# Extra TensorE matmuls between the routing phase and the expert loop of the fused two-layer kernel

A Trainium2 kernel in raw Bass, reviewed for correctness before it was run.

## The reference

~~~python
import numpy as np
import jax
import jax.numpy as jnp
def _softmax(x, axis=-1):
    return jax.nn.softmax(x, axis=axis)
def _gelu(x):
    return jax.nn.gelu(x, approximate=True)
def _silu(x):
    return jax.nn.silu(x)
def _sigmoid(x):
    return jax.nn.sigmoid(x)
def _layernorm(x, axis=-1, eps=1e-05):
    m = jnp.mean(x, axis=axis, keepdims=True)
    v = jnp.var(x, axis=axis, keepdims=True)
    return (x - m) / jnp.sqrt(v + eps)
def _scatter_add(tgt, idx, src, axis=0):
    return tgt.at[idx].add(src)
def _segment_sum(src, seg, n):
    return jax.ops.segment_sum(src, seg, n)
kernel_name = 'mk_seq_preln_d2_jaxref_r8_30d22e'
def setup_inputs(seed: int=0):
    np.random.seed(seed)
    _w = jnp.asarray
    def _L0_attn_setup():
        import jax, jax.numpy as jnp
        import numpy as np
        B, L, D, H, K = (8, 256, 128, 16, 31)
        D_CONV = D // H
        EPS = 1e-06
        key = jax.random.key(seed)
        ks = jax.random.split(key, 5)
        return {'x': jax.random.normal(ks[0], (B, L, D), dtype=jnp.float32), 'W_pe': jax.random.normal(ks[1], (D_CONV, 2 * K), dtype=jnp.float32) * 0.1, 'b_pe': jnp.zeros((2 * K,), dtype=jnp.float32), 'stt_energy': jnp.ones((1, H, 1, K), dtype=jnp.float32) + 0.02 * jax.random.normal(ks[2], (1, H, 1, K), dtype=jnp.float32), 'W_fc': jax.random.normal(ks[3], (D, D), dtype=jnp.float32) / jnp.sqrt(jnp.float32(D)), 'gamma': jnp.ones((D,), dtype=jnp.float32), 'beta': jnp.zeros((D,), dtype=jnp.float32)}
    _L0_attn_in = _L0_attn_setup()
    def _L0_ffn_setup():
        import jax, jax.numpy as jnp
        import numpy as np
        BLOCK = 16
        _GRID = jnp.array([0.0, 0.5, 1.0, 1.5, 2.0, 3.0, 4.0, 6.0], dtype=jnp.float32)
        _MID = jnp.array([0.25, 0.75, 1.25, 1.75, 2.5, 3.5, 5.0], dtype=jnp.float32)
        def fp4_quant_dequant(x):
            shape = x.shape
            xb = x.reshape(shape[:-1] + (shape[-1] // BLOCK, BLOCK))
            scale = jnp.max(jnp.abs(xb), axis=-1, keepdims=True) / 6.0
            scale = jnp.maximum(scale, jnp.float32(1e-12))
            xn = xb / scale
            idx = jnp.searchsorted(_MID, jnp.abs(xn))
            q = _GRID[idx] * jnp.sign(xn) * scale
            return q.reshape(shape)
        def fp4_linear(x, w):
            xq = fp4_quant_dequant(x)
            wq = fp4_quant_dequant(w)
            return jnp.einsum('bsk,nk->bsn', xq, wq)
        key = jax.random.key(seed)
        k1, k2, k3, k4 = jax.random.split(key, 4)
        H, I = (128, 352)
        x = jax.random.normal(k1, (4, 512, H), dtype=jnp.float32)
        w_gate = jax.random.normal(k2, (I, H), dtype=jnp.float32) * 0.02
        w_up = jax.random.normal(k3, (I, H), dtype=jnp.float32) * 0.02
        w_down = jax.random.normal(k4, (H, I), dtype=jnp.float32) * 0.02
        return {'x': x, 'w_gate': w_gate, 'w_up': w_up, 'w_down': w_down}
    _L0_ffn_in = _L0_ffn_setup()
    def _L1_attn_setup():
        import jax, jax.numpy as jnp
        import numpy as np
        DIM = 128
        HEADS = 16
        HD = DIM // HEADS
        HID = 4 * DIM
        TPF = 1374
        LR = 0.1
        NS_ITERS = 5
        TTT_STEPS = 2
        B, S = (2, 4)
        SN = S * TPF
        def _newton_schulz(G, iters=NS_ITERS):
            a, b, c = (3.4445, -4.775, 2.0315)
            X = G / (jnp.linalg.norm(G) + 1e-07)
            transposed = G.shape[0] > G.shape[1]
            if transposed:
                X = X.T
            for _ in range(iters):
                A = X @ X.T
                X = a * X + (b * A + c * (A @ A)) @ X
            return X.T if transposed else X
        def _muon_update(p, g):
            return p - LR * _newton_schulz(g)
        key = jax.random.key(seed)
        ks = jax.random.split(key, 8)
        inp = {'x': jax.random.normal(ks[0], (B, SN, DIM), jnp.float32), 'qkv_w': jax.random.normal(ks[1], (DIM, 3 * DIM), jnp.float32) * DIM ** (-0.5), 'qkv_b': jnp.zeros((3 * DIM,), jnp.float32), 'qn_scale': jnp.ones((HD,), jnp.float32), 'qn_bias': jnp.zeros((HD,), jnp.float32), 'kn_scale': jnp.ones((HD,), jnp.float32), 'kn_bias': jnp.zeros((HD,), jnp.float32), 'ttt_gate': jax.random.normal(ks[2], (DIM, HID), jnp.float32) * DIM ** (-0.5), 'ttt_val': jax.random.normal(ks[3], (DIM, HID), jnp.float32) * DIM ** (-0.5), 'ttt_proj': jax.random.normal(ks[4], (HID, DIM), jnp.float32) * HID ** (-0.5), 'proj_w': jax.random.normal(ks[5], (DIM, DIM), jnp.float32) * DIM ** (-0.5), 'proj_b': jnp.zeros((DIM,), jnp.float32)}
        return inp
    _L1_attn_in = _L1_attn_setup()
    def _L1_ffn_setup():
        import jax, jax.numpy as jnp
        import numpy as np
        E = 8
        K = 2
        CF = 1.2
        D = 128
        F = 512
        B, S = (4, 128)
        key = jax.random.key(seed)
        ks = jax.random.split(key, 4)
        def init(k, shape, fan_in):
            return jax.random.normal(k, shape, jnp.float32) * (1.0 / np.sqrt(fan_in))
        return {'x': jax.random.normal(ks[0], (B, S, D), jnp.float32), 'Wg': init(ks[1], (D, E), D), 'bg': jnp.zeros((E,), jnp.float32), 'W1': init(ks[2], (E, D, F), D), 'b1': jnp.zeros((E, F), jnp.float32), 'W2': init(ks[3], (E, F, D), F), 'b2': jnp.zeros((E, D), jnp.float32)}
    _L1_ffn_in = _L1_ffn_setup()
    _d = {'L0_attn_x': _L0_attn_in['x'], 'L0_attn_W_pe': _L0_attn_in['W_pe'], 'L0_attn_b_pe': _L0_attn_in['b_pe'], 'L0_attn_stt_energy': _L0_attn_in['stt_energy'], 'L0_attn_W_fc': _L0_attn_in['W_fc'], 'L0_attn_gamma': _L0_attn_in['gamma'], 'L0_attn_beta': _L0_attn_in['beta'], 'L0_ffn_w_gate': _L0_ffn_in['w_gate'], 'L0_ffn_w_up': _L0_ffn_in['w_up'], 'L0_ffn_w_down': _L0_ffn_in['w_down'], 'L1_attn_qkv_w': _L1_attn_in['qkv_w'], 'L1_attn_qkv_b': _L1_attn_in['qkv_b'], 'L1_attn_qn_scale': _L1_attn_in['qn_scale'], 'L1_attn_qn_bias': _L1_attn_in['qn_bias'], 'L1_attn_kn_scale': _L1_attn_in['kn_scale'], 'L1_attn_kn_bias': _L1_attn_in['kn_bias'], 'L1_attn_ttt_gate': _L1_attn_in['ttt_gate'], 'L1_attn_ttt_val': _L1_attn_in['ttt_val'], 'L1_attn_ttt_proj': _L1_attn_in['ttt_proj'], 'L1_attn_proj_w': _L1_attn_in['proj_w'], 'L1_attn_proj_b': _L1_attn_in['proj_b'], 'L1_ffn_Wg': _L1_ffn_in['Wg'], 'L1_ffn_bg': _L1_ffn_in['bg'], 'L1_ffn_W1': _L1_ffn_in['W1'], 'L1_ffn_b1': _L1_ffn_in['b1'], 'L1_ffn_W2': _L1_ffn_in['W2'], 'L1_ffn_b2': _L1_ffn_in['b2']}
    _x0 = _d['L0_attn_x']
    _d['L0_attn_x'] = jax.random.normal(jax.random.fold_in(jax.random.key(seed), 1), (8, 512, 128), dtype=_x0.dtype)
    del _x0
    return _d
def reference(L0_attn_x, L0_attn_W_pe, L0_attn_b_pe, L0_attn_stt_energy, L0_attn_W_fc, L0_attn_gamma, L0_attn_beta, L0_ffn_w_gate, L0_ffn_w_up, L0_ffn_w_down, L1_attn_qkv_w, L1_attn_qkv_b, L1_attn_qn_scale, L1_attn_qn_bias, L1_attn_kn_scale, L1_attn_kn_bias, L1_attn_ttt_gate, L1_attn_ttt_val, L1_attn_ttt_proj, L1_attn_proj_w, L1_attn_proj_b, L1_ffn_Wg, L1_ffn_bg, L1_ffn_W1, L1_ffn_b1, L1_ffn_W2, L1_ffn_b2):
    def _L0_attn_ref(x, W_pe, b_pe, stt_energy, W_fc, gamma, beta):
        import jax, jax.numpy as jnp
        import numpy as np
        B, L, D, H, K = (8, 256, 128, 16, 31)
        D_CONV = D // H
        EPS = 1e-06
        b, l, d_model = x.shape
        d = d_model // H
        residual = x
        avg = jnp.cumsum(x, axis=1) / jnp.arange(1, l + 1, dtype=x.dtype)[None, :, None]
        ci = avg.reshape(b, l, H, d).transpose(0, 2, 1, 3).reshape(b * H, l, d)
        pc = ci @ W_pe + b_pe
        dyn, gate = (pc[..., :K], pc[..., K:])
        stt = jnp.broadcast_to(stt_energy, (b, H, 1, K)).reshape(b * H, 1, K)
        energy = stt + jax.nn.sigmoid(gate) * dyn
        w = jax.nn.softmax(energy, axis=-1)
        t_idx = jnp.arange(l)[:, None]
        k_idx = jnp.arange(K)[None, :]
        w = jnp.where(t_idx + k_idx - (K - 1) >= 0, w, jnp.zeros((), x.dtype))
        padded = jnp.pad(ci, ((0, 0), (K - 1, 0), (0, 0)))
        out = jnp.zeros((b * H, l, d), dtype=x.dtype)
        for kk in range(K):
            out = out + w[:, :, kk:kk + 1] * padded[:, kk:kk + l, :]
        conv_loc = out.reshape(b, H, l, d).transpose(0, 2, 1, 3).reshape(b, l, d_model)
        v = conv_loc @ W_fc.T + residual
        mu = jnp.mean(v, axis=-1, keepdims=True)
        var = jnp.var(v, axis=-1, keepdims=True)
        v = (v - mu) / jnp.sqrt(var + EPS) * gamma + beta
        return v
    def _L0_ffn_ref(x, w_gate, w_up, w_down):
        import jax, jax.numpy as jnp
        import numpy as np
        BLOCK = 16
        _GRID = jnp.array([0.0, 0.5, 1.0, 1.5, 2.0, 3.0, 4.0, 6.0], dtype=jnp.float32)
        _MID = jnp.array([0.25, 0.75, 1.25, 1.75, 2.5, 3.5, 5.0], dtype=jnp.float32)
        def fp4_quant_dequant(x):
            shape = x.shape
            xb = x.reshape(shape[:-1] + (shape[-1] // BLOCK, BLOCK))
            scale = jnp.max(jnp.abs(xb), axis=-1, keepdims=True) / 6.0
            scale = jnp.maximum(scale, jnp.float32(1e-12))
            xn = xb / scale
            idx = jnp.searchsorted(_MID, jnp.abs(xn))
            q = _GRID[idx] * jnp.sign(xn) * scale
            return q.reshape(shape)
        def fp4_linear(x, w):
            xq = fp4_quant_dequant(x)
            wq = fp4_quant_dequant(w)
            return jnp.einsum('bsk,nk->bsn', xq, wq)
        gate = fp4_linear(x, w_gate)
        y = fp4_linear(x, w_up)
        h = jax.nn.silu(gate) * y
        return fp4_linear(h, w_down)
    def _L1_attn_ref(x, qkv_w, qkv_b, qn_scale, qn_bias, kn_scale, kn_bias, ttt_gate, ttt_val, ttt_proj, proj_w, proj_b):
        import jax, jax.numpy as jnp
        import numpy as np
        DIM = 128
        HEADS = 16
        HD = DIM // HEADS
        HID = 4 * DIM
        TPF = 1374
        LR = 0.1
        NS_ITERS = 5
        TTT_STEPS = 2
        B, S = (2, 4)
        SN = S * TPF
        def _newton_schulz(G, iters=NS_ITERS):
            a, b, c = (3.4445, -4.775, 2.0315)
            X = G / (jnp.linalg.norm(G) + 1e-07)
            transposed = G.shape[0] > G.shape[1]
            if transposed:
                X = X.T
            for _ in range(iters):
                A = X @ X.T
                X = a * X + (b * A + c * (A @ A)) @ X
            return X.T if transposed else X
        def _muon_update(p, g):
            return p - LR * _newton_schulz(g)
        Bx, SNx, _ = x.shape
        qkv = x @ qkv_w + qkv_b
        q, k, v = jnp.split(qkv, 3, axis=-1)
        q = q.reshape(Bx, SNx, HEADS, HD)
        k = k.reshape(Bx, SNx, HEADS, HD)
        q = q / (jnp.linalg.norm(q, axis=-1, keepdims=True) + 1e-06) * qn_scale + qn_bias
        k = k / (jnp.linalg.norm(k, axis=-1, keepdims=True) + 1e-06) * kn_scale + kn_bias
        q_ttt = q.reshape(-1, DIM)
        k_ttt = k.reshape(-1, DIM)
        v_ttt = v.reshape(-1, DIM)
        theta = {'gate': ttt_gate, 'val': ttt_val, 'proj': ttt_proj}
        def loss_fn(p):
            h = jax.nn.swish(k_ttt @ p['gate']) * (k_ttt @ p['val'])
            pred = h @ p['proj']
            return jnp.mean((pred - v_ttt) ** 2)
        for _ in range(TTT_STEPS):
            grads = jax.grad(loss_fn)(theta)
            theta = {kk: _muon_update(theta[kk], grads[kk]) for kk in theta}
        h_q = jax.nn.swish(q_ttt @ theta['gate']) * (q_ttt @ theta['val'])
        o = h_q @ theta['proj'] @ proj_w + proj_b
        return o.reshape(Bx, SNx, DIM)
    def _L1_ffn_ref(x, Wg, bg, W1, b1, W2, b2):
        import jax, jax.numpy as jnp
        import numpy as np
        E = 8
        K = 2
        CF = 1.2
        D = 128
        F = 512
        B, S = (4, 128)
        Bx, Sx, Dx = x.shape
        T = Bx * Sx
        xt = x.reshape(T, Dx)
        logits = xt @ Wg + bg
        probs = jax.nn.softmax(logits, axis=-1)
        gate_vals, exp_idx = jax.lax.top_k(probs, K)
        gate_vals = gate_vals / jnp.sum(gate_vals, axis=-1, keepdims=True)
        capacity = int(np.ceil(CF * T * K / E))
        eidx = exp_idx.T.reshape(-1)
        gv = gate_vals.T.reshape(-1)
        oh = jax.nn.one_hot(eidx, E, dtype=jnp.int32)
        pos = jnp.sum((jnp.cumsum(oh, axis=0) - oh) * oh, axis=-1)
        keep = pos < capacity
        pos_c = jnp.where(keep, pos, capacity)
        xk = jnp.tile(xt, (K, 1))
        buf = jnp.zeros((E, capacity + 1, Dx), x.dtype)
        buf = buf.at[eidx, pos_c].add(jnp.where(keep[:, None], xk, 0.0))
        buf = buf[:, :capacity]
        h = jax.nn.gelu(jnp.einsum('ecd,edf->ecf', buf, W1) + b1[:, None, :], approximate=True)
        ye = jnp.einsum('ecf,efd->ecd', h, W2) + b2[:, None, :]
        ye = jnp.concatenate([ye, jnp.zeros((E, 1, Dx), ye.dtype)], axis=1)
        gathered = ye[eidx, pos_c] * (gv * keep.astype(gv.dtype))[:, None]
        out = jnp.sum(gathered.reshape(K, T, Dx), axis=0)
        return out.reshape(Bx, Sx, Dx)
    x = L0_attn_x
    x = x + _L0_attn_ref(_layernorm(x, axis=-1), L0_attn_W_pe, L0_attn_b_pe, L0_attn_stt_energy, L0_attn_W_fc, L0_attn_gamma, L0_attn_beta)
    x = x + _L0_ffn_ref(_layernorm(x, axis=-1), L0_ffn_w_gate, L0_ffn_w_up, L0_ffn_w_down)
    x = x + _L1_attn_ref(_layernorm(x, axis=-1), L1_attn_qkv_w, L1_attn_qkv_b, L1_attn_qn_scale, L1_attn_qn_bias, L1_attn_kn_scale, L1_attn_kn_bias, L1_attn_ttt_gate, L1_attn_ttt_val, L1_attn_ttt_proj, L1_attn_proj_w, L1_attn_proj_b)
    x = x + _L1_ffn_ref(_layernorm(x, axis=-1), L1_ffn_Wg, L1_ffn_bg, L1_ffn_W1, L1_ffn_b1, L1_ffn_W2, L1_ffn_b2)
    return x
_drawn_inputs = setup_inputs
def setup_inputs(seed=0):
    import zlib
    import numpy as np
    out = dict(_drawn_inputs(seed))
    spreads = {'L0_attn_b_pe': (0.0, 2.0),
     'L0_attn_gamma': (1.0, 0.2),
     'L0_attn_beta': (0.0, 0.1),
     'L1_attn_qkv_b': (0.0, 0.454),
     'L1_attn_qn_scale': (1.0, 0.6),
     'L1_attn_qn_bias': (0.0, 0.485),
     'L1_attn_kn_scale': (1.0, 0.6),
     'L1_attn_kn_bias': (0.0, 1.418),
     'L1_attn_proj_b': (0.0, 0.1),
     'L1_ffn_bg': (0.0, 0.1),
     'L1_ffn_b1': (0.0, 0.328),
     'L1_ffn_b2': (0.0, 0.1)}
    factors = {'L0_attn_W_pe': 27.158,
     'L0_attn_stt_energy': 28.022,
     'L0_ffn_w_gate': 4.369,
     'L0_ffn_w_up': 4.241,
     'L0_ffn_w_down': 4.431}
    for name, (base, spread) in spreads.items():
        noise = np.random.default_rng([zlib.crc32(name.encode()), seed]).standard_normal(out[name].shape)
        drawn = base * np.exp(spread * noise) if base else spread * noise
        out[name] = jnp.asarray(drawn.astype(out[name].dtype))
    for name, factor in factors.items():
        out[name] = (out[name] * factor).astype(out[name].dtype)
    return out
~~~

## The kernel before

This version passed the check below.

Parts that the change does not touch are left out, as marked.

~~~python
from contextlib import ExitStack
import numpy as np
import concourse.bass as bass
from concourse import mybir
F32 = mybir.dt.float32
I32 = mybir.dt.int32
U32 = mybir.dt.uint32
ALU = mybir.AluOpType
ACT = mybir.ActivationFunctionType
AX = mybir.AxisListType
P = 128
STOP = 99
class Signal:
    def __init__(self, sem, unit, credit):
        self.sem, self.unit, self.credit = sem, unit, credit
    def at(self, count):
        return count * self.unit + self.credit * self.unit
    def again(self, total):
        return Signal(self.sem, self.unit, self.credit + total)
def build(nc, L0_attn_x, L0_attn_W_pe, L0_attn_b_pe, L0_attn_stt_energy, L0_attn_W_fc, L0_attn_gamma,
          L0_attn_beta, L0_ffn_w_gate, L0_ffn_w_up, L0_ffn_w_down, L1_attn_qkv_w, L1_attn_qkv_b,
          L1_attn_qn_scale, L1_attn_qn_bias, L1_attn_kn_scale, L1_attn_kn_bias, L1_attn_ttt_gate,
          L1_attn_ttt_val, L1_attn_ttt_proj, L1_attn_proj_w, L1_attn_proj_b, L1_ffn_Wg, L1_ffn_bg,
          L1_ffn_W1, L1_ffn_b1, L1_ffn_W2, L1_ffn_b2, out):
    NB, L, D = L0_attn_x.shape
    T = NB * L
    NT = T // P
    TPB = L // P
    K = L0_attn_stt_energy.shape[-1]
    H = L0_attn_stt_energy.shape[1]
    HD = D // H
    HG = 4
    KP = 32
    GP = HG * KP
    NG = H // HG
    PAD = K - 1
    LN_EPS, GN_EPS = 1e-5, 1e-6
    with ExitStack() as ctx:
        def sb(name, *shape, dt=F32):
            return ctx.enter_context(nc.sbuf_tensor(name, list(shape), dt))
        def signal(name, unit=1, credit=0):
            s = Signal(ctx.enter_context(nc.semaphore(name)), unit, credit)
# ... lines 43 to 46 left out
        banks = ctx.enter_context(nc.psum_tensor("banks", [P, 8, 512], F32))
        bank = [banks[:, i, :] for i in range(8)]
        X = sb("X", P, NT, D)
        XN = sb("XN", P, NT, D)
# ... lines 51 to 99 left out
        N_FIRST = 4
        block = ctx.enter_context(nc.Block())
        n_consts = [0]
        BL = 32
        NBL = L // BL
        WIN = 2 * BL
        GW = NBL * WIN
        FIRST_TAP = BL - PAD
# ... lines 108 to 113 left out
        NBAND = 3
# ... lines 115 to 137 left out
        TURN, DYN, GATE, FCB, ACC = 0, (1, 4), (2, 5), 3, (6, 7)
        WQB = (1, 2, 4)
        band_dram = nc.dram_tensor("band_scratch", (NB * NG * P * GW,), F32, kind="Internal").ap()
        X_PARTS = ((0, 2), (2, 5), (5, NB))
        FIRST_TILES = X_PARTS[0][1] * TPB
# ... lines 143 to 178 left out
        FI = L0_ffn_w_gate.shape[0]
        FC = -(-FI // P)
        FP = FC * P
        QN = TPB * FI
        HB = view(0, NT, FI)
# ... lines 184 to 215 left out
        SMALL = 2.0 ** 22
# ... lines 217 to 220 left out
        HID = L1_attn_ttt_gate.shape[1]
        HC = HID // P
        NH2 = 2 * H
        QK = view(0, NT, 2 * D)
        NE = L1_ffn_W1.shape[0]
        VN = view(2 * T // P * D, NT, D + NE)
        VN_END = 2 * T // P * D + NT * (D + NE)
        SQ = view(VN_END, NT, 2 * D)
# ... lines 229 to 247 left out
        assert o5 <= 30000, o5
        w_qkv = sb("w_qkv", P, 3 * D + NE)
        b_qkv = sb("b_qkv", P, 3 * D + NE)
        w_router = w_qkv[:, 3 * D:]
        router_sums = band_turned.again(NB * NG)
        router_made = conv_mm.again(NB * NG)
# ... lines 254 to 258 left out
        k_dram = nc.dram_tensor("k_scratch", (NB, P, L), F32, kind="Internal").ap()
        kT_dram = nc.dram_tensor("kT_scratch", (NB, D, L), F32, kind="Internal").ap()
        qT_dram = nc.dram_tensor("qT_scratch", (NB, D, L), F32, kind="Internal").ap()
# ... lines 262 to 283 left out
        STEPS = 2
        LR = 0.1
        NS_A, NS_B, NS_C, NS_ITERS = 3.4445, -4.775, 2.0315, 5
        GRAD_SCALE = 2.0 / (T * D)
        NORM_EPS = 1e-7 / GRAD_SCALE
# ... lines 289 to 304 left out
        GR = view(o7 + 2 * HID, 3, HID)
        GT = view(o7 + 5 * HID, 3, HC, P)
# ... lines 307 to 311 left out
        NS_K = NS_B / (2 * NS_C)
        NS_E = NS_A - NS_B * NS_B / (4 * NS_C)
        kI = sb("kI", P, P)
        eI = sb("eI", P, P)
        MAT_ORDER = (1, 2, 0)
# ... lines 317 to 328 left out
        PW = sb("PW", P, HC, D + NE)
        quarter = banks[:, 6:8, :].rearrange("p b (h c) -> p (b h) c", h=2)
        qT_l = view(0, 2, L)
        FRING = 3
# ... lines 333 to 343 left out
        FF = L1_ffn_W1.shape[2]
        TOPK = 2
        ROUTE_PREFIX = 15
        CAP = -(-(12 * T * TOPK) // (10 * NE))
        FCH = FF // P
        CT = -(-CAP // P)
        CL = CAP - (CT - 1) * P
        CQ = -(-CAP // 3)
        QS = [(i * L, min(L, CAP - i * L)) for i in range(3)]
        ROW_ORDER = [(q, c) for q in range(3) for c in range(FCH)]
# ... lines 354 to 356 left out
        NEK = TOPK * NE
# ... lines 358 to 361 left out
        REGION = NE * CAP
        ROWS = TOPK * REGION
        RW = D + 3
        FR, ZR = 19, 15
# ... lines 366 to 368 left out
        XR = view(17000, NT, RW)
        o9 = 17000 + NT * RW
        RS, CS, PS = 7, 12, 5
        GL = view(o9, TPB, NE)
        o9 += TPB * NE
        NA = TOPK * NT
        LG, PR, PR2, EQ, CO = (view(o9 + i * NT * NE, NT, NE) for i in range(5))
        o9 += 5 * NT * NE
        OHK = view(o9, NT, NEK)
# ... lines 378 to 385 left out
        ROW = view(o9, 12, NT)
# ... lines 387 to 393 left out
        gates_apart = signal("gates_apart")
        put_at = sb("put_at", P, NA, dt=U32)
        buf_dram = nc.dram_tensor("expert_in_scratch", (ROWS, RW), F32, kind="Internal").ap()
        out_rows_dram = out.rearrange("b t d -> (b t) d")
# ... lines 398 to 402 left out
        N_FILLED = 6 + REGION // (P * FR) + 1
        fill_made = signal("fill_made")
        rt_made = signal("rt_made")
        filled = band_in[2].again(HG * NB)
        scattered = signal("scattered", 16)
        o10 = 0
        W1_l = view(o10, 2, FF)
# ... lines 410 to 430 left out
        NQ = 4
# ... lines 432 to 434 left out
        PIECES = [(4 * q, min(4 * q + 4, CT)) for q in range(3)]
        bn_load = [qT_saved[s].again(NB // 2) for s in range(2)]
        yo_put = [signal(f"yo_put{s}", 16) for s in range(3)]
        YO_BASE, ISSUED = (1, 1, 0), (TPB, TPB, CT - 2 * TPB)
# ... lines 439 to 441 left out
        YO_FIRST = 1
# ... lines 443 to 457 left out
        CHAIN_OF = {0: 1, 1: 2}
        STEPS_BEFORE = {0: 0, 1: 11}
        lot_steps = [22]
        LOTS = [(0, 28), (0, 16), (28, 32), (16, 32), (0, 24), (24, 32)]
# ... lines 462 to 555 left out
        WQ = w_tmp[:, 0, :].rearrange("p (a b) -> p a b", b=P)
# ... lines 557 to 660 left out
        X_SHAPE, H_SHAPE = (TPB, D // 16), (TPB, FI // 16)
# ... lines 662 to 671 left out
        XB = X[:].rearrange("p (b c) d -> p b (c d)", b=NB)
        XNB = XN[:].rearrange("p (b c) d -> p b (c d)", b=NB)
        @block.sync
        def _(sp):
# ... lines 676 to 688 left out
            def later_consts():
                const(w_qkv[:, 0:3 * D], L1_attn_qkv_w)
                const(b_qkv[:, 0:3 * D], L1_attn_qkv_b.partition_broadcast(P))
                for t, v in ((q_scale, L1_attn_qn_scale), (q_bias, L1_attn_qn_bias), (k_scale, L1_attn_kn_scale), (k_bias, L1_attn_kn_bias)):
# ... lines 693 to 803 left out
            store_x(NQ - 1)
            sp.wait_ge(scattered.sem, scattered.at(NA))
            for q, (c0, c1) in enumerate(PIECES):
                for k, dst in ((0, bn_l), (1, b2_l)):
# ... lines 808 to 821 left out
        def _(pool):
# ... lines 823 to 1001 left out
            def scatter(a):
                pool.indirect_dma_start(
                    out=buf_dram, out_offset=bass.IndirectOffsetOnAxis(ap=put_at[:, a:a + 1], axis=0),
                    in_=XR[:, a // TOPK, :], in_offset=None, bounds_check=last_row, oob_is_err=False).then_inc(scattered.sem, scattered.unit)
            pool.wait_ge(filled.sem, filled.at(N_FILLED))
            GA = TPB * TOPK
# ... lines 1008 to 1334 left out
        def _(pe):
# ... lines 1336 to 1495 left out
            for i in range(NB + 4):
                if i < NB:
                    pe.wait_ge(xT5_ready.sem, xT5_ready.at(i + 1))
                    for j in range(TPB):
                        if j == TPB - 1 and i + 1 < NB:
                            xT5_transposes(i + 1)
                        if i:
                            pe.wait_ge(v_biased.sem, v_biased.at((i - 1) * TPB + j + 1))
                        nc.tensor.matmul(bank[2 + j][:, 0:3 * D + NE], xT5[:, i % 2, j * P:(j + 1) * P], w_qkv[:], start=True, stop=True).then_inc(qkv_mm.sem, qkv_mm.unit)
                if 3 <= i < NB + 3:
                    turn_kq(i - 3)
# ... lines 1507 to 1510 left out
            pe.wait_ge(qT_ready.sem, qT_ready.at(NB))
            def mm(out_, lhsT, rhs, start=True, stop=True):
                return nc.tensor.matmul(out_, lhsT, rhs, start=start, stop=stop)
            for r in range(STEPS):
                def slot(c):
                    return (c // TPB) % 2, c % TPB
                def hidden_a(n, c):
                    N, (s, j) = r * NT + n, slot(c)
                    pe.wait_ge(tt["s"].sem, tt["s"].at(N))
                    mm(bank[0][:], kT_l[:, s, j * P:(j + 1) * P], Wg_[:]).then_inc(tt["a"].sem, tt["a"].unit)
                def hidden_b(n, c):
                    N, (s, j) = r * NT + n, slot(c)
                    pe.wait_ge(tt["m"].sem, tt["m"].at(N))
                    mm(bank[1][:], kT_l[:, s, j * P:(j + 1) * P], Wv_[:]).then_inc(tt["b"].sem, tt["b"].unit)
                def grad_gate(n, c):
                    s, j = slot(c)
                    pe.wait_ge(tt["da"].sem, tt["da"].at(r * NT + n + 1))
                    mm(bank[6][:], k_l[:, s, j, :], t_da[:, c % 2, :], start=c == 0, stop=n is NT - 1).then_inc(tt["gG"].sem, tt["gG"].unit)
                def grad_val(n, c):
                    s, j = slot(c)
                    pe.wait_ge(tt["db"].sem, tt["db"].at(r * NT + n + 1))
                    mm(bank[7][:], k_l[:, s, j, :], t_db[:, c % 2, :], start=c == 0, stop=n is NT - 1).then_inc(tt["gV"].sem, tt["gV"].unit)
                def grad_proj(n, c):
                    mm(bank[5][:], t_dp[:, c % 2, :], t_h[:, c % 2, :], start=c == 0, stop=n is NT - 1).then_inc(tt["gP"].sem, tt["gP"].unit)
                def tile_(n, c):
                    N, q = r * NT + n, c % 2
# ... lines 1537 to 1542 left out
                        grad_gate(n - 1, c - 1)
                    last = isinstance(n, int) and n == NT - 1
                    if not last:
                        if (c + 1) % TPB == 0:
                            group_loaded(n + 1, c + 1)
                        hidden_a(n + 1, c + 1)
                    pe.wait_ge(tt["hT"].sem, tt["hT"].at(N + 1))
                    pe.wait_ge(tt["dp"].sem, tt["dp"].at(N))
                    if r and c == 0:
                        pe.wait_ge(ns["pT"].sem, ns["pT"].at(r))
                    for x in range(HC):
                        t = mm(bank[3][:, 0:P], hT[:, q, x * P:(x + 1) * P], Wp_[:, x, :], start=x == 0, stop=x == HC - 1)
                    t.then_inc(tt["pred"].sem, tt["pred"].unit)
                    if c:
                        grad_val(n - 1, c - 1)
                    pe.wait_ge(tt["dp"].sem, tt["dp"].at(N + 1))
                    pe.wait_ge(tt["dpT"].sem, tt["dpT"].at(N))
                    nc.tensor.transpose(bank[3][:, P:2 * P], t_dp[:, q, :], ident[:]).then_inc(tt["dpT_mm"].sem, tt["dpT_mm"].unit)
                    if not last:
                        hidden_b(n + 1, c + 1)
                    pe.wait_ge(tt["dpT"].sem, tt["dpT"].at(N + 1))
                    pe.wait_ge(tt["db"].sem, tt["db"].at(N))
                    mm(bank[4][:], t_dpT[:, q, :], WpT[:]).then_inc(tt["dh"].sem, tt["dh"].unit)
                    grad_proj(n, c)
                def group_loaded(n, c):
                    s = (c // TPB) % 2
                    if isinstance(n, int):
                        pe.wait_ge(k_load[s].sem, k_load[s].at(NB * r + 2 * (n // (2 * TPB)) + 2))
                    else:
                        pe.wait_ge(k_load[s].sem, k_load[s].at(NB * r + 2 * (c // (2 * TPB)) + 2 + loop_i(n, c) * 2))
                def loop_i(n, c):
                    return iteration[0]
                group_loaded(0, 0)
                if r:
                    pe.wait_ge(ns["upd"].sem, ns["upd"].at(3 * r - 2))
                hidden_a(0, 0)
                if r:
                    pe.wait_ge(ns["upd"].sem, ns["upd"].at(3 * r - 1))
                hidden_b(0, 0)
                if r:
                    pe.wait_ge(ns["upd"].sem, ns["upd"].at(3 * r))
                    pe.wait_ge(folded.sem, folded.at(3))
                    pe.wait_ge(ex["b1"].sem, ex["b1"].at(1))
                    for c in range(HC):
                        t = nc.tensor.transpose(bank[7][:, c * P:(c + 1) * P], WpT[:, c * P:(c + 1) * P], ident[:])
                    t.then_inc(ns["pT_mm"].sem, ns["pT_mm"].unit)
                tile_(0, 0)
                tile_(1, 1)
                iteration = [None]
                with pe.Fori(0, 3) as i:
                    iteration[0] = i
                    for c in range(2, 10):
                        tile_(8 * i + c, c)
                for n in range(26, NT):
                    tile_(n, n)
                grad_gate(NT - 1, NT - 1)
                grad_val(NT - 1, NT - 1)
                pe.wait_ge(tt["db"].sem, tt["db"].at((r + 1) * NT))
                for m in range(3):
                    pe.wait_ge(ns["grad"].sem, ns["grad"].at(3 * r + m + 1))
                    for c in range(HC):
                        t = nc.tensor.transpose(bank[1 + m][:, c * P:(c + 1) * P], GR[:, m, c * P:(c + 1) * P], ident[:])
                    t.then_inc(ns["gT_mm"].sem, ns["gT_mm"].unit)
                pe.wait_ge(ns["sq"].sem, ns["sq"].at(3 * r + 3))
                pe.wait_ge(tt["s"].sem, tt["s"].at((r + 1) * NT))
                mm(bank[0][:, 0:3], ones[:], gsm[:, 0, 0:3]).then_inc(ns["ssum"].sem, ns["ssum"].unit)
                for m in range(3):
                    pe.wait_ge(ns["gT"].sem, ns["gT"].at(3 * r + m + 1))
                    pe.wait_ge(ns["grad"].sem, ns["grad"].at(3 * r + 3))
                    for c in range(HC):
                        t = mm(bank[4 + m][:, 0:P], GT[:, m, c, :], GT[:, m, c, :], start=c == 0, stop=c == HC - 1)
                    t.then_inc(ns["gram_mm"].sem, ns["gram_mm"].unit)
                if r == 0:
                    for i in range(2):
                        pe.wait_ge(yo_put[i].sem, yo_put[i].at(YO_FIRST))
                    nc.tensor.transpose(bank[7][:, 3 * P:3 * P + NE * FCH], b1_n[:], ident[0:NE * FCH, 0:NE * FCH])
                    nc.tensor.transpose(bank[7][:, 0:P], w_proj[:, 0:D], ident[:])
                    nc.tensor.transpose(bank[7][:, P:2 * P], b_proj[:], ident[:]).then_inc(fold_mm.sem, fold_mm.unit)
                    pe.wait_ge(folded.sem, folded.at(1))
                    mm(bank[7][:, 2 * P:2 * P + NE], junk[:, 0:P], w_router)
                    mm(bank[7][:, 2 * P + NE:2 * P + 2 * NE], junk[:, P:2 * P], w_router).then_inc(fold_mm.sem, fold_mm.unit)
                for it in range(NS_ITERS):
                    z, y = 3 * (NS_ITERS * r + it), 3 * ((NS_ITERS - 1) * r + it)
                    for m in range(3):
                        pe.wait_ge(ns["Q"].sem, ns["Q"].at(z + m + 1))
                        mm(bank[4 + m][:, 0:P], nsQ[:, m, :], nsQ[:, m, :]).then_inc(ns["Q2"].sem, ns["Q2"].unit)
                    if it < NS_ITERS - 1:
                        for m in range(3):
                            pe.wait_ge(ns["B"].sem, ns["B"].at(z + m + 1))
                            mm(bank[4 + m][:, P:2 * P], nsQ[:, m, :], nsB[:, it % 2, m, :]).then_inc(ns["C_mm"].sem, ns["C_mm"].unit)
                        for m in range(3):
                            pe.wait_ge(ns["C"].sem, ns["C"].at(y + m + 1))
                            mm(bank[4 + m][:, 3 * P:4 * P], nsB[:, it % 2, m, :], nsC[:, m, :]).then_inc(ns["A_mm"].sem, ns["A_mm"].unit)
                    if it:
                        for m in range(3):
                            pe.wait_ge(ns["B"].sem, ns["B"].at(z + m + 1))
                            if it > 1:
                                pe.wait_ge(ns["M"].sem, ns["M"].at(y - 6 + m + 1))
                            mm(bank[m][:, 0:P], nsB[:, it % 2, m, :], nsB[:, 0, m, :] if it == 1 else nsM[:, m, :]).then_inc(ns["M_mm"].sem, ns["M_mm"].unit)
                for m in MAT_ORDER:
                    pe.wait_ge(ns["M"].sem, ns["M"].at(3 * (NS_ITERS - 1) * (r + 1) - 2 + max(m, 1)))
                    mm(bank[4 + m][:], nsM[:, m, :], GR[:, m, :]).then_inc(ns["upd_mm"].sem, ns["upd_mm"].unit)
            def projection_weights():
                pe.wait_ge(ns["upd"].sem, ns["upd"].at(3 * STEPS))
                pe.wait_ge(yo_put[0].sem, yo_put[0].at(YO_FIRST))
                for c in range(HC):
                    t = mm(quarter[:, c, 0:D + NE], WpT[:, c * P:(c + 1) * P], w_proj[:])
                t.then_inc(pw_mm.sem, pw_mm.unit)
            def fwd_out(g, s):
                if g == 0:
                    pe.wait_ge(pw_ready.sem, pw_ready.at(1))
                if g:
                    pe.wait_ge(x3_ready.sem, x3_ready.at(g))
                    pe.wait_ge(rt["raw"].sem, rt["raw"].at(g))
                if g >= 2:
                    pe.wait_ge(rt["place"].sem, rt["place"].at(PS * (g - 2) + 1))
                for c in range(HC):
                    pe.wait_ge(f_hr.sem, f_hr.at(g * HC + c + 1))
                    for j in range(TPB):
                        t = mm(quarter[:, j, 0:D + NE], f_h[:, s, c, j * P:(j + 1) * P], PW[:, c, :], start=c == 0 and j % 2 == 0, stop=c == HC - 1 and j % 2 == 1)
                t.then_inc(f_o.sem, f_o.unit)
            pe.wait_ge(rt_made.sem, rt_made.at(10))
            def earlier_choices(g):
                pe.wait_ge(rt["index"].sem, rt["index"].at(g + 1))
                pe.wait_ge(rt["raw"].sem, rt["raw"].at(min(g + 2, NB)))
                if g:
                    pe.wait_ge(rt["put"].sem, rt["put"].at(g))
                at = D + NE
                here = quarter[:, 3, at:at + TPB * NEK]
                mm(here, before[:], gr.unsqueeze(1).to_broadcast([P, TPB, NEK]), stop=False)
                mm(here, ones[:], run[:].unsqueeze(1).to_broadcast([P, TPB, NEK]), start=False, stop=False)
                for j in range(TPB - 1):
                    n = g * TPB + j
                    t = mm(quarter[:, 3, at + (j + 1) * NEK:at + TPB * NEK], ident[:], OHK[:, n:n + 1, :].to_broadcast([P, TPB - 1 - j, NEK]), start=False, stop=j == TPB - 2)
                t.then_inc(rt["prefix_mm"].sem, rt["prefix_mm"].unit)
            pe.wait_ge(ns["upd"].sem, ns["upd"].at(3 * STEPS - 1))
            for g in range(NB + 2):
                if g < NB:
                    s = g % 2
                    pe.wait_ge(q_load[s].sem, q_load[s].at(g // 2 + 1))
                    for c in range(HC):
                        z = g * HC + c
                        if z >= FRING:
                            pe.wait_ge(f_hr.sem, f_hr.at(z + 1 - FRING))
                        mm(bank[2 * (z % FRING)][:], Wg_[:, c * P:(c + 1) * P], qT_l[:, s, :])
                        mm(bank[2 * (z % FRING) + 1][:], Wv_[:, c * P:(c + 1) * P], qT_l[:, s, :]).then_inc(f_ab.sem, f_ab.unit)
                        if z == 1:
                            projection_weights()
                        if c == 1 and g >= 2:
                            earlier_choices(g - 2)
                    fwd_out(g, s)
                else:
                    earlier_choices(g - 2)
            pe.wait_ge(rt["put"].sem, rt["put"].at(NB))
            mm(bank[7][:, 0:NE], ones[:], run[:, 0:NE]).then_inc(rt["counted"].sem, rt["counted"].unit)
            def row_transposes(e, s, q):
                if q == 0:
                    pe.wait_ge(merged.sem, merged.at(e + 1))
                pe.wait_ge(ex["bT"].sem, ex["bT"].at(3 * e + q + 1 - 2))
                for j in range(4 * q, min(4 * q + 4, CT)):
                    r = P if j < CT - 1 else CL
                    t = nc.tensor.transpose(bank[(q + s) % 2][:, (j % 4) * P:(j % 4) * P + r], bn_l[0:r, s, j, 0:D], ident[0:r, 0:r])
                t.then_inc(ex["tr"].sem, ex["tr"].unit)
            def out_rows(e, s, q):
                pe.wait_ge(ex["y"].sem, ex["y"].at(3 * e + q + 1 - 3))
                for j in range(4 * q, min(4 * q + 4, CT)):
                    r = P if j < CT - 1 else CL
                    for c in range(FCH):
                        t = mm(bank[5 + q][0:r, (j % 4) * D:(j % 4 + 1) * D], hE[:, c, j * P:j * P + r], W2_l[:, s, c, :],
                               start=c == 0, stop=c == FCH - 1)
                t.then_inc(ex["y_mm"].sem, ex["y_mm"].unit)
            def expert(e, i, s, last=False):
                pe.wait_ge(w_load[s].sem, w_load[s].at(2 * (i + 1)))
                for z, (q, c) in enumerate(ROW_ORDER):
                    at, w = QS[q]
                    if c == 0:
                        pe.wait_ge(ex["bT"].sem, ex["bT"].at(3 * e + q + 1))
                    pe.wait_ge(ex["gelu"].sem, ex["gelu"].at(e * FCH * 3 + z + 1 - 3))
                    mm(bank[2 + z % 3][:, 0:w], W1_l[:, s, c * P:(c + 1) * P], bT[:, at:at + w]).then_inc(ex["h_mm"].sem, ex["h_mm"].unit)
                    if (q, c) == Y0_AFTER:
                        pe.wait_ge(ex["gelu"].sem, ex["gelu"].at(e * FCH * 3 + FCH))
                        out_rows(e, s, 0)
                    if (q, c) == TURN_AFTER and not last:
                        row_transposes(e + 1, 1 - s, 0)
                        row_transposes(e + 1, 1 - s, 1)
                for q in (1, 2):
                    pe.wait_ge(ex["gelu"].sem, ex["gelu"].at(e * FCH * 3 + (q + 1) * FCH))
                    out_rows(e, s, q)
                    if q == 1 and not last:
                        row_transposes(e + 1, 1 - s, 2)
            for q, (c0, c1) in enumerate(PIECES):
                pe.wait_ge(piece_merged.sem, piece_merged.at(q + 1))
                if q == 2:
                    pe.wait_ge(ex["bT"].sem, ex["bT"].at(1))
                for j in range(c0, c1):
                    r = P if j < CT - 1 else CL
                    t = nc.tensor.transpose(bank[q % 2][:, (j % 4) * P:(j % 4) * P + r], bn_l[0:r, 0, j, 0:D], ident[0:r, 0:r])
                t.then_inc(ex["tr"].sem, ex["tr"].unit)
            with pe.Fori(0, NE // 2 - 1) as i:
                for s in range(2):
                    expert(2 * i + s, i, s)
            expert(NE - 2, NE // 2 - 1, 0)
            expert(NE - 1, NE // 2 - 1, 1, last=True)
            pe.wait_ge(ex["bT"].sem, ex["bT"].at(3 * NE))
        @block.vector
        def _(dve):
            dve.wait_ge(made.sem, made.at(1))
            nc.vector.reciprocal(inv_count[:], inv_count[:]).then_inc(counts_made.sem, counts_made.unit)
            dve.wait_ge(x_first.sem, x_first.at(1))
            layernorm_stats(X, 0, FIRST_TILES)
            layernorm_ve(dve, 0, LN_EPS, 0, FIRST_TILES)
            layernorm_inv(dve, 0, 0, FIRST_TILES)
            layernorm_shift(0, FIRST_TILES)
            dve.wait_ge(counts_made.sem, counts_made.at(1))
            def scan(b):
                if not 0 <= b < NB:
                    return
                dve.wait_ge(turned.sem, turned.at(b + 1))
                if b:
                    dve.wait_ge(averaged.sem, averaged.at(b))
                nc.vector.tensor_tensor_scan(cum, ones[:, 0:1].to_broadcast([P, L]), bank[TURN][:], 0.0, ALU.mult, ALU.add).then_inc(scanned.sem, scanned.unit)
            def energy_rows(b, g):
                if not 0 <= b < NB:
                    return
                n = NG * b + g
                dve.wait_ge(energy_ready.sem, energy_ready.at(n + 1))
                if b:
                    dve.wait_ge(w_ready.sem, w_ready.at(n - NG + 1))
                nc.vector.transpose(e_rows[:, g].rearrange("p i k -> p (i k)"), en[:, g % 2, :]).then_inc(energy_turned.sem, energy_turned.unit)
            def row_maximum(b, g):
                if not 0 <= b < NB:
                    return
                n = NG * b + g
                dve.wait_ge(energy_turned.sem, energy_turned.at(n + 1))
                nc.vector.tensor_reduce(emax[:, g, :], e_rows[:, g, :, 0:K], AX.X, ALU.max).then_inc(e_max.sem, e_max.unit)
            def weight_sums(b, g):
                if not 0 <= b < NB:
                    return
                n = NG * b + g
                dve.wait_ge(e_exp.sem, e_exp.at(n + 1))
                nc.vector.tensor_reduce(esum[:, g, :], e_rows[:, g, :, 0:K], AX.X, ALU.add).then_inc(e_sum.sem, e_sum.unit)
                dve.wait_ge(e_sum.sem, e_sum.at(n + 1))
                nc.vector.reciprocal(einv[:, g, :], esum[:, g, :]).then_inc(e_inv.sem, e_inv.unit)
            def rows_of_ci(b):
                if not 0 <= b < NB:
                    return
                dve.wait_ge(averaged.sem, averaged.at(b + 1))
                if b:
                    dve.wait_ge(diag_ready.sem, diag_ready.at(b))
                nc.vector.transpose(ci_rows, ciT[:, b % 2, :]).then_inc(ci_turned.sem, ci_turned.unit)
            def turn_band(b, g):
                if not 0 <= b < NB:
                    return
                n = NG * b + g
                dve.wait_ge(band_in[g].sem, band_in[g].at(HG * (b + 1)))
                if n >= NBAND:
                    dve.wait_ge(conv_mm.sem, conv_mm.at(n - NBAND + 1))
                nc.vector.transpose(band[:, n % NBAND, :], landed_w[:, g, :]).then_inc(band_turned.sem, band_turned.unit)
            def residual(b):
                if not 0 <= b < NB:
                    return
                dve.wait_ge(fc.sem, fc.at(b + 1))
                nc.vector.tensor_tensor(XNB[:, b, :], bank[FCB][:], XNB[:, b, :], ALU.add).then_inc(res_ready.sem, res_ready.unit)
                dve.wait_ge(res_ready.sem, res_ready.at(b + 1))
                for n in range(b * TPB, (b + 1) * TPB):
                    nc.vector.bn_stats(stats[:, n, :], XN[:, n, :]).then_inc(ln["stats"].sem, ln["stats"].unit)
            dve.wait_ge(x_in[0].sem, x_in[0].at(1))
            layernorm_stats(X, FIRST_TILES, X_PARTS[1][1] * TPB)
            dve.wait_ge(cols_mm.sem, cols_mm.at(1))
            nc.vector.tensor_copy(head_cols[:], bank[FCB][:, 0:NG + 2]).then_inc(cols_ready.sem, cols_ready.unit)
            scan(0)
            dve.wait_ge(x_in[1].sem, x_in[1].at(1))
            layernorm_stats(X, X_PARTS[1][1] * TPB, NT)
            layernorm_ve(dve, 1, LN_EPS, FIRST_TILES, NT)
            scan(1)
            energy_rows(0, 0)
            rows_of_ci(0)
            row_maximum(0, 0)
            for b in range(-1, NB):
                energy_rows(b + 1, 1)
                turn_band(b, 1)
                row_maximum(b + 1, 1)
                energy_rows(b + 1, 2)
                weight_sums(b + 1, 0)
                energy_rows(b + 1, 3)
                row_maximum(b + 1, 2)
                if b == -1:
                    layernorm_inv(dve, 1, FIRST_TILES, NT)
                    layernorm_shift(FIRST_TILES, NT)
                weight_sums(b + 1, 1)
                row_maximum(b + 1, 3)
                turn_band(b, 2)
                turn_band(b, 3)
                weight_sums(b + 1, 2)
                weight_sums(b + 1, 3)
                if b >= 3:
                    weight_levels(dve, b - 3)
                scan(b + 3)
                if b == 0:
                    dve.wait_ge(wfcT_mm.sem, wfcT_mm.at(1))
                    nc.vector.tensor_copy(w_fcT[:], bank[FCB][:, 0:P]).then_inc(wfcT_ready.sem, wfcT_ready.unit)
                residual(b - 1)
                turn_band(b + 1, 0)
                energy_rows(b + 2, 0)
                rows_of_ci(b + 2)
                row_maximum(b + 2, 0)
            lot_ve(dve, GN_FIRST, 2 * NT - TPB)
            def first_sum(b):
                dve.wait_ge(xbeta_ready.sem, xbeta_ready.at(b + 1))
                dve.wait_ge(gamma_applied.sem, gamma_applied.at(b + 1))
                nc.vector.tensor_tensor(XB[:, b, :], XNB[:, b, :], XB[:, b, :], ALU.add).then_inc(x1_ready.sem, x1_ready.unit)
                dve.wait_ge(x1_ready.sem, x1_ready.at(b + 1))
                for n in range(b * TPB, (b + 1) * TPB):
                    nc.vector.bn_stats(stats[:, n, :], X[:, n, :]).then_inc(ln["stats"].sem, ln["stats"].unit)
            lot_rstd(dve, GN_FIRST)
            residual(NB - 1)
            for b in range(4):
                first_sum(b)
            lot_ve(dve, LN_FIRST, 2 * NT + 4 * TPB)
            lot_ve(dve, GN_LAST, 2 * NT + 4 * TPB)
            lot_rstd(dve, LN_FIRST)
            lot_rstd(dve, GN_LAST)
            first_sum(4)
            dve.wait_ge(wqT_ready.sem, wqT_ready.at(3))
            def make_h(g, j):
                n = g * TPB + j
                dve.wait_ge(silu_ready.sem, silu_ready.at(n + 1))
                nc.vector.tensor_tensor(HB[:, n, :], silu[:, j % 2, :], bank[4 + j % 2][:, 0:FI], ALU.mult).then_inc(h_ready.sem, h_ready.unit)
            block_maxima(dve, 0)
            block_factors(dve, 0)
            first_sum(5)
            block_maxima(dve, 1)
            block_factors(dve, 1)
            level_bits(dve, 0)
            level_add(dve, 0)
            level_less(dve, 0)
            first_sum(6)
            first_sum(7)
            lot_ve(dve, LN_LAST, 3 * NT)
            for k in range(1, NB):
                more = k >= 2
                if more:
                    make_h(k - 2, 0)
                block_maxima(dve, k + 1)
                block_factors(dve, k + 1)
                if more:
                    make_h(k - 2, 1)
                level_bits(dve, k)
                level_add(dve, k)
                if more:
                    make_h(k - 2, 2)
                level_less(dve, k)
                if k == 1:
                    lot_rstd(dve, LN_LAST)
                if more:
                    make_h(k - 2, 3)
            for j in range(TPB):
                make_h(NB - 2, j)
                if j == 0:
                    block_maxima(dve, NB + 1)
                    block_factors(dve, NB + 1)
            for j, v in enumerate((k_scale, k_bias, q_scale, q_bias)):
                make_h(NB - 1, j)
                nc.vector.tensor_copy(tiled4[:, j, :].rearrange("p (h d) -> p h d", d=HD), v[:].unsqueeze(1).to_broadcast([P, H, HD])).then_inc(wide_made.sem, wide_made.unit)
            dve.wait_ge(h_ready.sem, h_ready.at(NT))
            for k in range(NB, 2 * NB):
                if NB + 2 <= k + 1 < 2 * NB:
                    block_maxima(dve, k + 1)
                level_bits(dve, k)
                if NB + 2 <= k + 1 < 2 * NB:
                    block_factors(dve, k + 1)
                level_add(dve, k)
                level_less(dve, k)
            dve.wait_ge(x2_ready.sem, x2_ready.at(NB - 2))
            layernorm_stats(X, *LOTS[LN3_FIRST])
            lot_ve(dve, LN3_FIRST, 3 * NT + LOTS[LN3_FIRST][1])
            lot_rstd(dve, LN3_FIRST)
            nc.vector.memset(b_qkv[:, 3 * D:], 0.0).then_inc(router_made.sem, router_made.unit)
            dve.wait_ge(router_sums.sem, router_sums.at(1))
            nc.vector.scalar_tensor_tensor(w_router, bank[3][:, 0:NE], -1.0 / D, w_rt[:], ALU.mult, ALU.add).then_inc(router_made.sem, router_made.unit)
            dve.wait_ge(x2_ready.sem, x2_ready.at(NB))
# ... lines 1924 to 1959 left out
            TT = nc.vector.tensor_tensor
            for r in range(STEPS):
# ... lines 1962 to 2034 left out
                for i, m in enumerate(MAT_ORDER):
                    W = (WpT, Wg_, Wv_)[m]
# ... lines 2037 to 2247 left out
_INS = ['L0_attn_x', 'L0_attn_W_pe', 'L0_attn_b_pe', 'L0_attn_stt_energy', 'L0_attn_W_fc', 'L0_attn_gamma',
# ... lines 2249 to 2252 left out
_OUTS = [((8, 512, 128), 'float32')]
def kernel(**inputs):
# ... lines 2255 to 2260 left out
    for name in _INS:
        a = _np.ascontiguousarray(inputs[name])
        arrays[f"in_{name}_dram"] = a
        args.append(nc.dram_tensor(f"in_{name}_dram", a.shape, _mybir.dt.from_np(a.dtype), kind="ExternalInput").ap())
    for i, (shape, dtype) in enumerate(_OUTS):
        dt = _mybir.dt.from_np(_np.dtype(dtype))
        args.append(nc.dram_tensor(f"out_{i}_dram", shape, dt, kind="ExternalOutput").ap())
# ... lines 2268 to 2272 left out
~~~

## The change

The change keeps the TensorEngine busy in the gap between the last routing matmul and the first expert. There the PE would otherwise idle while the scattered token rows are loaded back and merged. Once all row scatters have completed, it issues five identity-by-`w_qkv` matmuls into bank 7 and discards the result. The array clock should then already be released from its idle throttle when the transposes and expert matmuls begin.

~~~diff
--- before.py
+++ after.py
@@ -1729,8 +1729,11 @@
                     pe.wait_ge(ex["gelu"].sem, ex["gelu"].at(e * FCH * 3 + (q + 1) * FCH))
                     out_rows(e, s, q)
                     if q == 1 and not last:
                         row_transposes(e + 1, 1 - s, 2)
+            pe.wait_ge(scattered.sem, scattered.at(NA))
+            for _ in range(5):
+                mm(bank[7][:, 0:3 * D + NE], ident[:], w_qkv[:])
             for q, (c0, c1) in enumerate(PIECES):
                 pe.wait_ge(piece_merged.sem, piece_merged.at(q + 1))
                 if q == 2:
                     pe.wait_ge(ex["bT"].sem, ex["bT"].at(1))
~~~

## The check

The check is the build for the chip, then a run in the instruction-level simulator with its race detector on. The run must end, and the outputs must be finite and agree with the reference within bounds. The ways it can end:

A. it passes
B. a data race: two accesses to the same memory (SBUF, PSUM or DRAM) that nothing orders, a PSUM bank conflict among them
C. a semaphore race: a wait that different increments can meet, or an increment or clear that is not ordered with a wait and can change what the wait sees
D. deadlock or hang: instructions wait on each other for ever, whether the build finds the cycle, the simulator stops, or the run times out
E. NaN or inf turns up in an output or on the way
F. wrong values: finite, but they differ from the reference by more than the check allows
G. a read of memory that was never written or still holds another tile's data, or an access out of bounds
H. the build refuses the kernel: no space, an operand or instruction that the hardware rules do not allow, or a check of the builder such as low-precision accumulation
I. the chip stops the program with an error

## The review, before the run

The added code is one wait on `scattered` and five matmuls that read `ident` and `w_qkv` and write `bank[7][:, 0:3 * D + NE]`. Nothing consumes the product, so the questions are legality, liveness, and who still uses bank 7.

**Shape and dtype.** 3·128 + 8 = 392 fp32 columns is under the 512 of one bank. `ident` is [128,128] and `w_qkv` is [128,392], both fp32. The qkv pass already issues a matmul with this rhs and width. `mm` defaults to `start=True, stop=True`, so each of the five overwrites and no accumulation group is open on the bank. Safe.

**Operands.** `w_qkv` has its own `sb` allocation and was fully read by the qkv matmuls. Its router columns were written by DVE and are read again in the `fold_mm` step. The lines shown contain no later writer. A reuse in the omitted lines is possible but unlikely.

**Wait count.** NT = 4096/128 = 32 and NA = 2·32 = 64. `scatter` adds 16 each time, so the target is 1024. `sp.wait_ge(scattered.sem, scattered.at(NA))` already relies on the same total. It is the full total, so partial completions of several DMAs cannot meet it early.

**Liveness.** The scatters need `put_at`, `XR` and `filled`. The PE has issued all its routing work before this wait, including the last `earlier_choices`. No visible scatter dependency lies on a later PE instruction. Safe.

**Earlier bank 7 users.** `quarter` indices 2 and 3 are bank 7.
- `fwd_out` writes columns 0–135 and 256–391. Their readers produce x3 and the logits, which feed `XR` and the choices, so a completed scatter should follow them.
- `earlier_choices` writes columns 392–455. Its reader feeds `put_at`, which also precedes the scatter.

**Latest bank 7 user, the least trusted place.** Directly before the expert section stands `mm(bank[7][:, 0:NE], ones[:], run[:, 0:NE]).then_inc(rt["counted"].sem, ...)`. It leaves first-choice counts in columns 0–7 for another engine. The new matmuls overwrite exactly those columns. PE program order covers write after write, but the reader must also have finished. The only new wait is `scattered`, so that read would have to be an ancestor of the last scatter.

The code suggests it is not:
- The count matmul waits on `rt["put"].at(NB)`, so the put step for every group, apparently the destination indices, is done before the counts exist.
- The scratch has `ROWS = TOPK * REGION`, one region per choice. SP loads both, into `bn_l` and `b2_l`, and they are merged afterwards.
- If second-choice positions already included the first-choice totals, two regions and a merge would be unnecessary.
- The counts are therefore most plausibly used in the merge, to decide which rows come from which region under the 1229-row capacity.

On that reading one branch is put → scatters → `scattered` → new matmuls. The other is put → count matmul → count read → merge. Nothing joins them before the overwrite. In time, a small PSUM copy would normally beat the scatter DMAs, so values might survive, but the race detector asks for a semaphore path.

The old kernel had such a path. Its next bank 7 write was `out_rows` with q = 2, behind `piece_merged`, `merged` and `ex["bT"]`. The new matmuls precede `piece_merged`. If the merge reads the counts straight from PSUM, the conflict is worse.

The opposite case remains open because the count reader is omitted. An omitted wait on Pool could place that read before the last scatters.

**Later bank 7 users.** The expert outputs follow in PE order and start with `start=c == 0`. No stale accumulation results.

**Numerics.** The product is never read by design. Finite inputs give finite values.

Chances: A 0.36, B 0.53, C 0.02, D 0.03, E 0.01, F 0.03, G 0.01, H 0.01, I 0.00.

Forecast: B

## The result

The version failed with a data race.

~~~text
PsumBankConflict: PSUM bank conflict (core 0): PE WRITE(banks) and the earlier DVE READ(banks) both use PSUM bank 7, partitions 0-31, and nothing orders them: the earlier instruction is DVE instruction #1713 and engine PE is only synchronized with DVE instructions through #1712. Two engines may not access one 2048-byte PSUM bank within the same 32-partition quadrant at the same time, reads included and whether or not their bytes overlap (here partitions 0-127 on DVE and 0-127 on PE): the bank is one single-ported RAM per partition and the hardware does not arbitrate. On trn2 the NEFF runs to completion and NRT reports TRAINIUM_NC_ERROR_TYPE_PSUM_COLLISION (NRT_EXEC_COMPLETED_WITH_ERR, code 1004), a colliding read can return corrupted data and a colliding Activation or DVE write is mostly dropped; measured for every pairing of a PE write, an Activation read or write and a DVE read or write in one block, clean across quadrants and across banks. Order the two with a semaphore wait, or put them on different banks. (neuron-cc's scheduler fences such pairs, in a pass concourse does not run; Tile serializes the accesses to each PSUM bank.)
Prior Instruction I-10362 : DVE TensorTensor wait:S[q_ready]>=1 out=[dt.float32@second_at_set:[[80, 128], [1, 80]]] in=[dt.float32@slot_at_set:[[10, 128], [0, 8], [1, 10]], dt.float32@banks_set+3584:[[4096, 128], [1, 8], [0, 10]]] op=AluOpType.is_ge  update:S[fp4_step]++1
Current Instruction I-6733 :  PE Matmult wait:S[scattered]>=1024 out=[dt.float32@banks_set+3584:[[4096, 128], [1, 392]]] in=[dt.float32@w_qkv_set:[[392, 128], [1, 392]], dt.float32@ident_set:[[128, 128], [1, 128]]] start_tensor_calc=True stop_tensor_calc=True tile_size=(128, 128) tile_position=(0, 0) 
~~~

## The repair

A later version passed the same check. Against the failing version:

~~~diff
--- before.py
+++ after.py
@@ -1726,19 +1726,19 @@
                         row_transposes(e + 1, 1 - s, 0)
                         row_transposes(e + 1, 1 - s, 1)
                 for q in (1, 2):
                     pe.wait_ge(ex["gelu"].sem, ex["gelu"].at(e * FCH * 3 + (q + 1) * FCH))
                     out_rows(e, s, q)
                     if q == 1 and not last:
                         row_transposes(e + 1, 1 - s, 2)
             pe.wait_ge(scattered.sem, scattered.at(NA))
             for _ in range(5):
-                mm(bank[7][:, 0:3 * D + NE], ident[:], w_qkv[:])
+                mm(bank[6][:, 0:3 * D + NE], ident[:], w_qkv[:])
             for q, (c0, c1) in enumerate(PIECES):
                 pe.wait_ge(piece_merged.sem, piece_merged.at(q + 1))
                 if q == 2:
                     pe.wait_ge(ex["bT"].sem, ex["bT"].at(1))
                 for j in range(c0, c1):
                     r = P if j < CT - 1 else CL
                     t = nc.tensor.transpose(bank[q % 2][:, (j % 4) * P:(j % 4) * P + r], bn_l[0:r, 0, j, 0:D], ident[0:r, 0:r])
                 t.then_inc(ex["tr"].sem, ex["tr"].unit)
             with pe.Fori(0, NE // 2 - 1) as i:
~~~

## Why

**The fault.** The new loop writes PSUM bank 7 while an earlier result in that bank may still be unread:

`mm(bank[7][:, 0:3 * D + NE], ident[:], w_qkv[:])`

The PE instruction before the new wait is the count matmul, `mm(bank[7][:, 0:NE], ones[:], run[:, 0:NE]).then_inc(rt["counted"].sem, rt["counted"].unit)`. It leaves NE = 8 columns of counts at the start of bank 7.

The tool's prior instruction is their reader. It reads `banks_set+3584` as `[[4096, 128], [1, 8], [0, 10]]`. The offset 3584 is 7·512, so this is bank 7 from column 0: eight columns, each repeated ten times. Ten is CT: CAP is 12·4096·2/80 = 1228.8 rounded up to 1229, which needs ten tiles of 128. DVE compares those counts with `slot_at` (`is_ge`) and writes 8·10 = 80 columns of `second_at`.

The tool's current instruction carries `wait:S[scattered]>=1024` and writes 392 columns at the same offset. NA = 64 scatters of 16 give 1024, so it is the first matmul after the new wait.

**Why nothing orders them.** PE program order puts the new matmul after the count matmul, but not after the count's read. The count matmul itself waits only for `rt["put"].at(NB)`. The new wait says that the scatters have finished, and the tool shows that this does not cover the read: "engine PE is only synchronized with DVE instructions through #1712", and the read is #1713. The scatters and the read run on two branches that do not meet before the overwrite.

In the kernel before the change, the next PE write to bank 7 was `out_rows` with q = 2, which comes after the waits on `piece_merged`. That version passed. The new matmuls stand ahead of those waits.

The bytes overlap here, in columns 0 to 7, but the message says the conflict holds "whether or not their bytes overlap". Moving the dummy output to other columns of bank 7 would therefore leave the fault in place (not run).

**The repair.** The only changed line sends the five results to `bank[6]`, and that version passed. It is a cure: the counts stay intact in bank 7, and PE no longer touches that bank before the merge.

The last earlier writes to bank 6 in the code shown are `fwd_out`'s `quarter` indices 0 and 1. `earlier_choices` and the count matmul both use bank 7, and the forward hidden matmuls use banks 0 to 5. The passing run shows that bank 6's earlier readers are ordered. Later, `out_rows` with q = 1 overwrites bank 6 in PE order with `start=c == 0`.

The `scattered` wait, the trip count of five and the operands `ident` and `w_qkv` are unchanged. The trip count and the operands play no part in the fault; the wait does, in that it does not cover the count read.

**Not settled.** The DVE source line of the read is omitted. So is the link between `rt["counted"]` and the `q_ready` wait printed on it. The tool does not say which wait ties PE to DVE #1712. Keeping bank 7 behind a wait on the count reader's own signal should also work (not run). No run shows whether the five matmuls gain any time.

## On a chip

It could do harm: the Trainium skill's PSUM page reports that a TensorE write and a VectorE read in one bank and quadrant at the same time raise `PSUM_COLLISION` (status 1004), and that the reader mostly gets wrong data. A matmul that ran before the read would also replace the counts that `second_at` is built from. Whether the two ever meet depends on when the last scatter completes and when DVE reaches and finishes the read, which nothing shown measures.

## The review in hindsight

The review was right, both in the letter and in the place. The deciding step was to look at the last write into bank 7 before the insertion, "Directly before the expert section stands `mm(bank[7][:, 0:NE], ones[:], run[:, 0:NE])…`", and to ask for its reader instead of stopping at PE program order. It then drew the two branches out of `rt["put"]` and found that "Nothing joins them before the overwrite."

The reader was in omitted lines. The review inferred its purpose from `ROWS = TOPK * REGION` and the two loads into `bn_l` and `b2_l`. The tool's `second_at` operand fits that inference. It left open that an omitted wait might place the read before the last scatters, and the run closed that.

It spoke of "a small PSUM copy" and also allowed for a read straight from PSUM; DVE in fact compares against the counts in PSUM directly. The ordering argument is the same either way.

## What to carry to other kernels

When a matmul with a discarded result is added, treat its output as a real write to a whole PSUM bank: find every result left in that bank and the signal that says each has been read. The producer's own completion, or a wait on a sibling branch such as a DMA, does not order that read. Check by bank and 32-partition quadrant, not by column, and prefer a bank whose last reader the wait already covers.
